# A change to a kernel

A Trainium2 kernel in raw Bass. Each change is traced through the code before it is run; then its result is given, and at the end why.

## The inputs

From the reference program:

~~~python
kernel_name = 'mk_lm_tower_d2_tok_ids512_r4_5a3b27'
~~~

The reference program's inputs, by name, type and shape:

~~~text
x: int32 [1, 2048]
L0_tok_conv_w: float32 [128, 8000, 3]
L0_attn_g: float32 [128]
L0_attn_W1: float32 [128, 128]
L0_attn_b1: float32 [128]
L0_attn_W2: float32 [128, 128]
L0_attn_b2: float32 [128]
L0_attn_dw_w: float32 [128, 128, 9]
L0_attn_dw_b: float32 [128]
L0_attn_pw_w: float32 [128, 128, 1]
L0_attn_pw_b: float32 [128]
L0_attn_Wi: float32 [128, 128]
L0_attn_bi: float32 [128]
L0_attn_Wr: float32 [128, 128]
L0_attn_br: float32 [128]
L0_attn_lam: float32 [128]
L0_attn_Wm1: float32 [128, 512]
L0_attn_bm1: float32 [512]
L0_attn_Wm2: float32 [512, 128]
L0_attn_bm2: float32 [128]
L0_ffn_Wg: float32 [128, 8]
L0_ffn_W1: float32 [8, 128, 128]
L0_ffn_b1: float32 [8, 128]
L0_ffn_W2: float32 [8, 128, 128]
L0_ffn_b2: float32 [8, 128]
L0_ffn_gamma: float32 [8, 128]
L0_ffn_beta: float32 [8, 128]
L1_attn_A: float32 [64, 64]
L1_attn_Bm: float32 [64, 128]
L1_attn_Cm: float32 [128, 64]
L1_attn_Dm: float32 [128, 128]
L1_attn_Wi: float32 [128, 128]
L1_attn_bi: float32 [128]
L1_attn_Wo: float32 [128, 128]
L1_attn_bo: float32 [128]
L1_attn_gamma: float32 [128]
L1_attn_beta: float32 [128]
L1_ffn_gate_w: float32 [16, 128]
L1_ffn_re_w1: float32 [16, 128, 512]
L1_ffn_re_b1: float32 [16, 512]
L1_ffn_re_w2: float32 [16, 512, 128]
L1_ffn_re_b2: float32 [16, 128]
L1_ffn_se_w1: float32 [2, 128, 512]
L1_ffn_se_b1: float32 [2, 512]
L1_ffn_se_w2: float32 [2, 512, 128]
L1_ffn_se_b2: float32 [2, 128]
~~~

## The kernel

This version passes the check below. Parts that the changes do not touch are left out, as marked.

~~~python
from contextlib import ExitStack
import concourse.bass as bass
from concourse import mybir
F32 = mybir.dt.float32
I32 = mybir.dt.int32
BF16 = mybir.dt.bfloat16
U32 = mybir.dt.uint32
ALU = mybir.AluOpType
ACT = mybir.ActivationFunctionType
AX = mybir.AxisListType
P = 128
T = 2048
NT = T // P
GT = 4
NG = NT // GT
GC = GT * P
TAPS0 = 3
K = 9
HALO = K // 2
MULT = 4
E0 = 8
E1 = 16
TOP1 = 4
SHARED = 2
ES = E1 + SHARED
FC = 4
NS = 64
LN_EPS = 1e-5
RMS_EPS = 1e-6
SQD = float(P) ** 0.5
SCAN_LEVELS = 7
POW_LEVELS = 4 + SCAN_LEVELS - 1
COLS = ["g", "b1", "b2", "dw_b", "pw_b", "bi", "br", "lam", "bm1_0", "bm1_1", "bm1_2", "bm1_3",
        "gamma", "beta"] + [f"moe_b1_{e}" for e in range(E0)]
ROW_BM2, ROW_BI, ROW_BO, ROW_B2, ROW_GAMMA = 0, 1, 2, 3, 3 + E0
ROWS = 3 + 2 * E0
FH = FC * P
XRING = 8
BODY = 2 * XRING
NACC = 4
RT = -(-(T * TOP1 // P + E1 - 1) // XRING) * XRING
LEAD = 2
GLEAD = 5
R_COMB = P
RW = P + E1
class BankQueue:
    def __init__(self, nc, ctx, name, banks, keys):
        self.banks = banks
        self.at = {key: n for n, key in enumerate(keys)}
        assert len(self.at) == len(keys)
        self.filled = ctx.enter_context(nc.semaphore(f"{name}_filled"))
        self.emptied = ctx.enter_context(nc.semaphore(f"{name}_emptied"))
        self.issued = 0
    def fill(self, pe, key):
        n = self.at[key]
        assert n == self.issued, (key, n, self.issued)
        self.issued += 1
        if n >= 2:
            pe.wait_ge(self.emptied, n - 1)
        return self.banks[n % 2]
    def full(self, eng, key):
        n = self.at[key]
        eng.wait_ge(self.filled, n + 1)
        return self.banks[n % 2]
    def taken(self, eng, key):
        eng.wait_ge(self.emptied, self.at[key] + 1)
def lm_tower_kernel(nc, ids, table, consts, cols, rows, attn_w, dw_w, wm1, wm2, moe_wg, moe_w1, moe_w2,
                    moe_beta, ssm_a, ssm_bT, ssm_c, ssm_d, ssm_wiT, ssm_woT, gate_wT, ffn_w1, ffn_w2, ffn_b1, ffn_b2,
                    consts_bf, slot_consts, rows_dram, sums_dram, out):
    with ExitStack() as ctx:
        def sb(name, shape, dt=F32):
            return ctx.enter_context(nc.sbuf_tensor(f"sb_{name}", shape, dt))
        def sem(name):
            return ctx.enter_context(nc.semaphore(name))
        ident = sb("ident", [P, P])
        iota = sb("iota", [P, E1])
        col = sb("col", [P, len(COLS)])
        row = sb("row", [P, ROWS * P])
        w_attn = sb("w_attn", [P, 5, P])
        w_conv = sb("w_conv", [P, K, P])
        b_conv = sb("b_conv", [P, 1])
        w_m1 = sb("w_m1", [P, MULT * P])
        w_m2 = sb("w_m2", [P, MULT, P])
        w_g0 = sb("w_g0", [P, E0])
        w_e1 = sb("w_e1", [P, E0, P])
        w_e2 = sb("w_e2", [P, E0, P])
        w_beta = sb("w_beta", [E0, P])
        w_a = sb("w_a", [NS, 2 * NS])
        w_bT = sb("w_bT", [P, NS])
        w_c = sb("w_c", [P, NS])
        w_d = sb("w_d", [P, P])
        w_iT = sb("w_iT", [P, P])
        w_oT = sb("w_oT", [P, P])
        w_g1 = sb("w_g1", [P, E1])
        w_b2 = sb("w_b2", [ES, P])
        w_sh1 = w_e1[:].rearrange("p e d -> p (e d)").rearrange("p (e f) -> p e f", e=SHARED)
        w_sh2 = w_e2[:].rearrange("p e d -> p (e d)").rearrange("p (e f) -> p e f", e=SHARED)
        b1T = sb("b1T", [P, ES * FC])
        tri = sb("tri", [P, P], BF16)
        ones = sb("ones", [P, P], BF16)
        numbers = sb("numbers", [P, NT + 1 + P + RT])
        id1, spare1 = numbers[:, 0:NT], numbers[:, NT:NT + 1]
        pos_no, tile_no = numbers[:, NT + 1:NT + 1 + P], numbers[:, NT + 1 + P:]
        def column(name):
            n = COLS.index(name)
            return col[:, n:n + 1]
        def spread_row(at, n=1):
            return row[:, at * P:(at + n) * P]
        tok = sb("tok", [P, NT + 2], I32)
        work = sb("work", [P, 8192])
        gathered = work[:, 0:(NT + 2) * TAPS0 * P].rearrange("p (j c) -> p j c", c=TAPS0 * P)
        h = sb("h", [P, NT, P])
        skip = sb("skip", [P, NT, P])
        x_row = sb("x_row", [P, NT, RW])
        xn = x_row[:, :, 0:P]
        xT = sb("xT", [P, NT * P])
        lpad = sb("lpad", [P, T + 2 * HALO])
        early = sb("early", [P, 4, T])
        gl, lx, rg, ig = (early[:, n, :] for n in range(4))
        late = sb("late", [P, 2, T])
        ra, rb = (late[:, n, :] for n in range(2))
        w_dw = late[:, 0, 0:K * P].rearrange("p (k c) -> p k c", c=P)
        zc = sb("zc", [P, 2, GC])
        sq = sb("sq", [P, 2, GC])
        bn = sb("bn", [P, NT, 6])
        mv = sb("mv", [P, NT, 2])
        std = sb("std", [P, NT])
        rstd = sb("rstd", [P, NT])
        nrm = sb("nrm", [P, NT])
        qs = sb("qs", [P, NT])
        lamv = sb("lamv", [P, 12])
        lg0 = sb("lg0", [P, NT, E0])
        top = sb("top", [P, NT, 8])
        topi = sb("topi", [P, NT, 8], U32)
        topf = sb("topf", [P, NT, 8])
        hot = sb("hot", [P, NT, E1])
        comb = sb("comb", [P, NT, ES])
        combT = sb("combT", [ES, NT * P])
        lg1 = sb("lg1", [P, NT, E1])
        sm = sb("sm", [P, 4, NT])
        ss = sb("ss", [P, NT, E0])
        sc = sb("sc", [P, NT, E0])
        wmean = sb("wmean", [P, 2 * E0])
        area_pow = sb("area_pow", [P, (POW_LEVELS + 1) * 2 * NS])
        area_q = sb("area_q", [P, NT * P])
        area_st = sb("area_st", [P, NT * P])
        powers = area_pow[0:NS, :].rearrange("s (k c) -> s k c", c=2 * NS)
        woC = sb("woC", [NS, P])
        woD = sb("woD", [P, P])
        qT = area_q[0:NS, :].rearrange("s (i c) -> s i c", c=P)
        st = area_st[0:NS, :].rearrange("s (i c) -> s i c", c=P)
        carry = sb("carry", [NS, P + 1])
        blank = sb("blank", [P, RW])
        choice = area_st[:, 0:TOP1 * NT * E1].rearrange("p (k i e) -> p k i e", k=TOP1, i=NT)
        chosen = sb("chosen", [P, NT, E1], BF16)
        rank = area_st[:, TOP1 * NT * E1:(TOP1 + 1) * NT * E1].rearrange("p (i e) -> p i e", i=NT)
        cnt = sb("cnt", [P, 6, E1])
        cnt_i = sb("cnt_i", [P, E1], I32)
        slot_f = sb("slot_f", [P, TOP1, NT])
        slot = sb("slot", [P, TOP1, NT], I32)
        past = area_pow[0:1, 0:RT * E1].rearrange("p (t e) -> p t e", e=E1)
        expert_f = sb("expert_f", [1, RT])
        expert_of = sb("expert_of", [1, RT], I32)
        spos = sb("spos", [P, TOP1, NT])
        stile = sb("stile", [P, TOP1, NT])
        slot_bits = sb("slot_bits", [P, TOP1, NT], I32)
        pos_hot = skip[:].rearrange("p (n k) c -> p n k c", k=TOP1)
        tile_hot = lpad[:, 0:4 * TOP1 * RT].rearrange("p (n k c) -> p n k c", n=4, k=TOP1)
        list_f = sb("list_f", [P, RT])
        unused = sb("unused", [P, RT])
        slot_list = sb("slot_list", [P, RT], I32)
        ids_in = sb("ids_in", [P, XRING], I32)
        xin = area_q[:, 0:XRING * RW].rearrange("p (n c) -> p n c", c=RW)
        xinT = area_q[:, XRING * RW:XRING * RW + 2 * P].rearrange("p (n c) -> p n c", c=P)
        yout = area_q[:, XRING * RW + 2 * P:XRING * RW + (2 + NACC) * P].rearrange("p (n c) -> p n c", c=P)
        w1_in = zc
        hT = sq[:].rearrange("p n (f c) -> p n f c", c=P)
        pst = ctx.enter_context(nc.psum_tensor("pst", [P, 8, GC], F32))
        bank = [pst[:, b, :] for b in range(8)]
        G, I = range(NG), range(NT)
        tr = BankQueue(nc, ctx, "transposed", bank[0:2],
                       [("xT_a", g) for g in G] + [("xT_b", g) for g in G] + [("xT_c", g) for g in G]
                       + [("combT0", g) for g in G] + [("xT_d", g) for g in G] + [("uT", g) for g in G]
                       + [("xT_e", g) for g in G] + [("list",)] + [("combT1", g) for g in G])
        ma = BankQueue(nc, ctx, "for_act", bank[2:4],
                       [("l2", g) for g in G] + [(w, c) for c in G for w in ("r", "i")]
                       + [("hid0", g, e) for g in G for e in range(E0)]
                       + [("hid1", g, e, f) for g in G for e in range(SHARED) for f in range(FC)])
        def ssm_keys(lo, hi):
            keys = []
            for i in range(lo, hi):
                keys += [("q", i)] + ([("pow", i)] if i < POW_LEVELS else [])
            return keys
        mv_keys = [("woC",), ("woD",)] + ssm_keys(0, NT // 2) + [("taps", n) for n in range(3)]
        mv_keys += [("l1", g) for g in G] + [("lx", c) for c in G] + ssm_keys(NT // 2, NT)
        mv_keys += [("wm1", g, m) for g in G for m in range(MULT)]
        mv_keys += [("state", i) for i in I] + [("carry", k) for k in range(SCAN_LEVELS)]
        mq = BankQueue(nc, ctx, "for_dve", bank[4:6], mv_keys)
        tm_keys = [("pT", g) for g in G] + [("out0", g) for g in G] + [("logit0", g) for g in G]
        tm_keys += [("y0", i, half) for i in range(2) for half in range(2)] + [("beta0", g) for g in G]
        tm_keys += [("y0", i, half) for i in range(2, NT) for half in range(2)]
        tm_keys += [("hm", g) for g in G] + [("y_ssm", g) for g in G] + [("logit1", g) for g in G]
        tm_keys += [("y1", 0), ("rank",), ("y1", 1), ("y1", 2), ("y1", 3)]
        tm_keys += [("b2", g) for g in G]
        tm = BankQueue(nc, ctx, "token_major", bank[6:8], tm_keys)
        ld_const = sem("ld_const")
        ld_ids = sem("ld_ids")
        ld_ssm = sem("ld_ssm")
        ld_attn = sem("ld_attn")
        ld_moe = sem("ld_moe")
        ld_rows = sem("ld_rows")
        ld_shared = sem("ld_shared")
        ld_w1 = sem("ld_w1")
        ld_w2 = sem("ld_w2")
        gathered_in = [sem(f"gathered_in{n}") for n in range(XRING)]
        blank_ready = sem("blank_ready")
        blank_stored = sem("blank_stored")
        rows_ready = sem("rows_ready")
        rows_stored = sem("rows_stored")
        pos_ready = sem("pos_ready")
        pos_hot_ready = sem("pos_hot_ready")
        tile_hot_ready = sem("tile_hot_ready")
        list_done = sem("list_done")
        ids_ready = sem("ids_ready")
        chosen_ready = sem("chosen_ready")
        slot_ready = sem("slot_ready")
        rx_filled, rx_emptied = sem("rx_filled"), sem("rx_emptied")
        rt_filled, rt_emptied = sem("rt_filled"), sem("rt_emptied")
        ry_filled, ry_emptied = sem("ry_filled"), sem("ry_emptied")
        summed = [sem(f"summed{a}") for a in range(NACC)]
        ld_sum = [sem(f"ld_sum{a}") for a in range(NACC)]
        dma_started = sem("dma_started")
        hid1_used = sem("hid1_used")
        total_ready = sem("total_ready")
        emb = [sem(f"emb{g}") for g in G]
        gate0 = sem("gate0")
        dve_step = sem("dve_step")
        pool_step = sem("pool_step")
        var_ready = sem("var_ready")
        std_ready = sem("std_ready")
# ... lines 241 to 265 left out
        X_A, X_B, X_C, X_D, X_U, X_E = (NG * n for n in range(6))
        V_A, V_C, V_D, V_U, V_E = (NG * n for n in range(5))
# ... lines 268 to 270 left out
        YR = 8
        def y_of(n):
            return early[:, 0:2, :].rearrange("p a (n c) -> p (a n) c", c=GC)[:, n % YR, :]
        def z_of(n):
            return early[:, 2:4, :].rearrange("p a (n c) -> p (a n) c", c=GC)[:, n % YR, :]
# ... lines 276 to 278 left out
        def routed_steps(eng, step, lead=LEAD):
            full = (RT - GLEAD - 1) // BODY
            for u in range(-lead, BODY):
                step(u, 0)
            with eng.Fori(1, full) as body:
                k = body * (BODY // XRING)
                for u in range(BODY):
                    step(u, k)
            for u in range(BODY * full, RT):
                step(u, 0)
        block = ctx.enter_context(nc.Block())
        @block.sync
        def _(sp):
# ... lines 292 to 311 left out
            sp.dma_start(rows_dram[T:T + P, :], blank[:]).then_inc(blank_stored, 16)
            for a in range(NACC):
                sp.dma_start(sums_dram[a].rearrange("(n p) c -> p n c", p=P),
                             blank[:, 0:P].unsqueeze(1).to_broadcast([P, NT + 1, P])).then_inc(blank_stored, 16)
# ... lines 316 to 322 left out
            sp.dma_start(rows_dram[0:T, :].rearrange("(p i) c -> p (i c)", i=NT),
                         x_row[:].rearrange("p i c -> p (i c)")).then_inc(rows_stored, 16)
            for a in range(NACC):
                sp.wait_ge(summed[a], 16 * (RT // NACC))
                if a == 0:
                    sp.wait_ge(ry_filled, RT)
# ... lines 329 to 334 left out
        def _(pool):
            steps = [0]
            def link(ins):
                steps[0] += 1
                ins.then_inc(pool_step, 1)
                pool.wait_ge(pool_step, steps[0])
# ... lines 341 to 377 left out
            pool.wait_ge(rows_stored, 16)
            pool.wait_ge(blank_stored, 16 * (1 + NACC))
            def gather_rows(n, k):
                pool.wait_ge(ids_ready, n + 1 + k * XRING)
                if n >= XRING or not isinstance(k, int):
                    pool.wait_ge(ry_emptied, n + 1 - XRING + k * XRING)
                pool.sem_inc(dma_started, 1)
                pool.indirect_dma_start(
                    out=xin[:, n % XRING, :], out_offset=None, in_=rows_dram,
                    in_offset=bass.IndirectOffsetOnAxis(ap=ids_in[:, n % XRING:n % XRING + 1], axis=0)
                    ).then_inc(gathered_in[n % XRING], 16)
            def add_rows(n, k):
                a = n % NACC
                pool.wait_ge(ry_emptied, n + 1 + k * XRING)
                if n >= NACC or not isinstance(k, int):
                    pool.wait_ge(summed[a], 16 * (n // NACC + k * (XRING // NACC)))
                pool.sem_inc(dma_started, 1)
                pool.indirect_dma_start(
                    out=sums_dram[a],
                    out_offset=bass.IndirectOffsetOnAxis(ap=ids_in[:, n % XRING:n % XRING + 1], axis=0),
                    in_=yout[:, a, :], in_offset=None, compute_op=ALU.add).then_inc(summed[a], 16)
            def step(s, k):
                if s + GLEAD < RT and s + GLEAD >= 0:
                    gather_rows(s + GLEAD, k)
                if s >= 0:
                    add_rows(s, k)
# ... lines 404 to 406 left out
            def root(first, g):
                s = slice(g * GT, (g + 1) * GT)
                act.wait_ge(var_ready, first + g + 1)
                if first == V_A:
                    nc.scalar.activation(nrm[:, s], mv[:, s, 1], ACT.Sqrt, scale=float(P))
                nc.scalar.activation(std[:, s], mv[:, s, 1], ACT.Sqrt, bias=eps_ln).then_inc(std_ready, 1)
            def take_xT(key, g, scale=None, bias=None):
                src = tr.full(act, (key, g))
                dst = xT[:, g * GC:(g + 1) * GC]
                if scale is None:
                    nc.scalar.copy(dst, src).then_inc(tr.emptied, 1)
                elif bias is None:
                    nc.scalar.activation(dst, src, ACT.Copy, scale=scale).then_inc(tr.emptied, 1)
                else:
                    nc.scalar.activation(dst, src, ACT.Identity, scale=scale, bias=bias).then_inc(tr.emptied, 1)
# ... lines 422 to 469 left out
            def hidden0(g, e):
                if g >= 2 and e == 0:
                    act.wait_ge(tm.filled, tm.at[("y0", (g - 1) * GT - 1, 1)] + 1)
                src = ma.full(act, ("hid0", g, e))
                nc.scalar.activation(hid0[:, g % 2, e, :], src, ACT.Relu,
                                     bias=column(f"moe_b1_{e}")).then_inc(ma.emptied, 1)
            def squares(i):
                for half in range(2):
                    tm.taken(act, ("y0", i, half))
                    y = y_of(2 * i + half)
                    for q in range(4):
                        e = 4 * half + q
                        ins = nc.scalar.activation(sq[:, half, q * P:(q + 1) * P], y[:, q * P:(q + 1) * P],
                                                   ACT.Square, accum_out=ss[:, i, e:e + 1])
                ins.then_inc(sq0_ready, 1)
                act.wait_ge(sq0_ready, i + 1)
                nc.scalar.activation(ss[:, i, :], ss[:, i, :], ACT.Sqrt, scale=1.0 / P,
                                     bias=eps_ln).then_inc(sd0_ready, 1)
# ... lines 488 to 514 left out
            def hidden1(g, e):
                n = g * SHARED + e
                if g and e < SHARED - 1:
                    act.wait_ge(hid1_used, g)
                elif g:
                    act.wait_ge(tm.filled, tm.at[("y1", g - 1)] + 1)
                for f in range(FC):
                    b = (E1 + e) * FC + f
                    src = ma.full(act, ("hid1", g, e, f))
                    nc.scalar.activation(hid1[:, n % 2, f, :], src, ACT.Gelu,
                                         bias=b1T[:, b:b + 1]).then_inc(ma.emptied, 1)
# ... lines 526 to 541 left out
            def step(s, k):
                n = s + 1
                if n < 0 or n >= RT:
                    return
                at = k * XRING + n
                act.wait_ge(rt_filled, at + 1)
                e = act.value_load(expert_of[0:1, bass.ds(at, 1)], min_val=0, max_val=E1 - 1)
                for f in range(FC):
                    ins = nc.scalar.activation(hT[:, n % 2, f, :], bank[4 + n % 2][:, f * P:(f + 1) * P],
                                               ACT.Gelu, bias=b1T[:, bass.ds(e * FC + f, 1)])
                ins.then_inc(rt_emptied, 1)
            routed_steps(act, step)
        @block.vector
        def _(dve):
            steps = [0]
            def mark(ins):
                steps[0] += 1
                ins.then_inc(dve_step, 1)
            def settle():
                dve.wait_ge(dve_step, steps[0])
            def link(ins):
                mark(ins)
                settle()
            def stats(src, g):
                for i in range(g * GT, (g + 1) * GT):
                    ins = nc.vector.bn_stats(bn[:, i, :], src[:, i, :])
                link(ins)
                for i in range(g * GT, (g + 1) * GT):
                    ins = nc.vector.bn_aggr(mv[:, i, :], bn[:, i, :])
                ins.then_inc(var_ready, 1)
# ... lines 572 to 584 left out
            def copy_out(queue, key, dst, rows=P, width=GC):
                src = queue.full(dve, key)
                nc.vector.tensor_copy(dst, src[0:rows, 0:width]).then_inc(queue.emptied, 1)
# ... lines 588 to 614 left out
            def ssm_copies(lo, hi):
                for i in range(lo, hi):
                    copy_out(mq, ("q", i), qT[:, i, :], NS, P)
                    if i < POW_LEVELS:
                        copy_out(mq, ("pow", i), powers[:, i + 1, :], NS, 2 * NS)
            def embed(g):
                s = slice(g * GT, (g + 1) * GT)
                dve.wait_ge(emb[g], 16 * ((GT + 2) if g == 0 else GT))
                if g == 0:
                    link(nc.vector.memset(gathered[0:1, 0, :], 0.0))
                link(nc.vector.tensor_tensor(h[:, s, :], gathered[:, g * GT:(g + 1) * GT, 0:P],
                                             gathered[:, g * GT + 1:(g + 1) * GT + 1, P:2 * P], ALU.add))
                link(nc.vector.tensor_tensor(h[:, s, :], h[:, s, :],
                                             gathered[:, g * GT + 2:(g + 1) * GT + 2, 2 * P:3 * P], ALU.add))
                stats(h, g)
            def norms_a(g):
                s = slice(g * GT, (g + 1) * GT)
                dve.wait_ge(std_ready, V_A + g + 1)
                link(nc.vector.reciprocal(rstd[:, s], std[:, s]))
                link(nc.vector.tensor_tensor(qs[:, s], nrm[:, s], rstd[:, s], ALU.mult))
                link(nc.vector.tensor_scalar(qs[:, s], qs[:, s], RMS_EPS, None, ALU.add))
                link(nc.vector.reciprocal(qs[:, s], qs[:, s]))
                link(nc.vector.scalar_tensor_tensor(out=qs[:, s], in0=qs[:, s], scalar=SQD, in1=rstd[:, s],
                                                    op0=ALU.mult, op1=ALU.mult))
                normalise(h, xn, V_A, g, scale=qs)
# ... lines 640 to 660 left out
            def centre_experts():
                dve.wait_ge(ld_moe, 96)
                link(nc.vector.tensor_reduce(wmean[:, 0:E0], w_e2[:], AX.X, ALU.add))
                link(nc.vector.tensor_reduce(wmean[:, E0:], spread_row(ROW_B2, E0).rearrange("p (e d) -> p e d", e=E0),
                                             AX.X, ALU.add))
                link(nc.vector.tensor_scalar(wmean[:], wmean[:], 1.0 / P, None, ALU.mult))
                for e in range(E0):
                    mark(nc.vector.tensor_scalar(w_e2[:, e, :], w_e2[:, e, :], wmean[:, e:e + 1], None, ALU.subtract))
                    b = spread_row(ROW_B2 + e)
                    ins = nc.vector.tensor_scalar(b, b, wmean[:, E0 + e:E0 + e + 1], None, ALU.subtract)
                ins.then_inc(centered, 1)
# ... lines 672 to 675 left out
            def recur(c):
                s = slice(c * GC, (c + 1) * GC)
                ma.taken(dve, ("i", c))
                link(nc.vector.tensor_tensor(ig[:, s], ig[:, s], lx[:, s], ALU.mult))
                dve.wait_ge(decay_ready, 3 * (c + 1))
                link(nc.vector.tensor_tensor(ig[:, s], ig[:, s], rb[:, s], ALU.mult))
                before = lx[:, c * GC - 1:c * GC] if c else 0.0
                link(nc.vector.tensor_tensor_scan(lx[:, s], ra[:, s], ig[:, s], before, ALU.mult, ALU.add))
# ... lines 684 to 716 left out
            def take_out0(g):
                s = slice(g * GT, (g + 1) * GT)
                dve.wait_ge(base_ready, g + 1)
                src = tm.full(dve, ("out0", g)).rearrange("p (i f) -> p i f", i=GT)
                nc.vector.tensor_tensor(h[:, s, :], src, h[:, s, :], ALU.add).then_inc(tm.emptied, 1)
                tm.taken(dve, ("out0", g))
                stats(h, g)
# ... lines 724 to 754 left out
            def one_hot(dst, tmp, k, weight, n, keep=None):
                out_ = dst if k == 0 else tmp
                io = iota[:, 0:n].unsqueeze(1).to_broadcast([P, NT, n])
                hit = out_ if keep is None else keep
                link(nc.vector.tensor_tensor(hit, io, topf[:, :, k:k + 1].to_broadcast([P, NT, n]), ALU.is_equal))
                link(nc.vector.tensor_tensor(out_, hit, weight.to_broadcast([P, NT, n]), ALU.mult))
                if k:
                    link(nc.vector.tensor_tensor(dst, dst, tmp, ALU.add))
            comb0 = comb[:, :, 0:E0]
            for k in range(2):
                one_hot(comb0, hot[:, :, 0:E0], k, sm[:, 2 + k, :].unsqueeze(2), E0)
            dve.sem_inc(comb0_ready, 1)
            def take_y(n):
                if n >= YR:
                    dve.wait_ge(sd0_ready, (n - YR) // 2 + 1)
                    dve.wait_ge(v0_ready, n - YR + 1)
                src = tm.full(dve, ("y0", n // 2, n % 2))
                nc.vector.tensor_tensor(y_of(n), src, spread_row(ROW_B2 + 4 * (n % 2), 4),
                                        ALU.add).then_inc(tm.emptied, 1)
            def add_tiles(i):
                dve.wait_ge(sd0_ready, i + 2)
                dve.wait_ge(v0_ready, 2 * (i + 2))
                link(nc.vector.reciprocal(sc[:, i:i + 2, :], ss[:, i:i + 2, :]))
                link(nc.vector.tensor_tensor(sc[:, i:i + 2, :], sc[:, i:i + 2, :], comb[:, i:i + 2, 0:E0], ALU.mult))
                for e in range(E0):
                    for t in (i, i + 1):
                        z = z_of(2 * t + e // 4)[:, (e % 4) * P:(e % 4 + 1) * P]
                        if e:
                            dve.wait_ge(dve_step, steps[0] - 1)
                        mark(nc.vector.scalar_tensor_tensor(out=h[:, t, :], in0=z, scalar=sc[:, t, e:e + 1],
                                                            in1=h[:, t, :], op0=ALU.mult, op1=ALU.add))
                    if e % 2 == 1 and i + 2 < NT:
                        take_y(2 * (i + 2) + e // 2)
                settle()
                dve.sem_inc(moe_ready, 2)
            for n in range(4):
                take_y(n)
            for g in G:
                s = slice(g * GT, (g + 1) * GT)
                src = tm.full(dve, ("beta0", g)).rearrange("p (i f) -> p i f", i=GT)
                nc.vector.tensor_tensor(h[:, s, :], src, h[:, s, :], ALU.add).then_inc(tm.emptied, 1)
            tm.taken(dve, ("beta0", NG - 1))
            for i in range(0, NT, 2):
                add_tiles(i)
                if i % GT:
                    stats(h, i // GT)
                elif i:
                    normalise(h, xn, V_D, i // GT - 1)
            normalise(h, xn, V_D, NG - 1)
            for g in G:
                s = slice(g * GT, (g + 1) * GT)
                src = tm.full(dve, ("hm", g)).rearrange("p (i f) -> p i f", i=GT)
                nc.vector.tensor_tensor(skip[:, s, :], src,
                                        spread_row(ROW_BI).unsqueeze(1).to_broadcast([P, GT, P]),
                                        ALU.add).then_inc(tm.emptied, 1)
                tm.taken(dve, ("hm", g))
                stats(skip, g)
            for g in G:
                normalise(skip, xn, V_U, g)
            for i in I:
                copy_out(mq, ("state", i), st[:, i, :], NS, P)
            mq.taken(dve, ("state", NT - 1))
            mark(nc.vector.tensor_copy(carry[:, 1:P + 1], st[:, NT - 1, :]))
            settle()
            dve.sem_inc(gate0_dve, 1)
            for k in range(SCAN_LEVELS):
                w = P - 2 ** k
                src = mq.full(dve, ("carry", k))
                nc.vector.tensor_tensor(carry[:, 1 + 2 ** k:P + 1], carry[:, 1 + 2 ** k:P + 1],
                                        src[0:NS, 0:w], ALU.add).then_inc(mq.emptied, 1)
                mq.taken(dve, ("carry", k))
            for g in G:
                s = slice(g * GT, (g + 1) * GT)
                dve.wait_ge(h2_base, g + 1)
                src = tm.full(dve, ("y_ssm", g)).rearrange("p (i f) -> p i f", i=GT)
                nc.vector.tensor_tensor(h[:, s, :], src, h[:, s, :], ALU.add).then_inc(tm.emptied, 1)
                tm.taken(dve, ("y_ssm", g))
                stats(h, g)
            def take_shared(g):
                s = slice(g * GT, (g + 1) * GT)
                src = tm.full(dve, ("y1", g)).rearrange("p (i f) -> p i f", i=GT)
                nc.vector.scalar_tensor_tensor(out=h[:, s, :], in0=src, scalar=1.0 / SHARED, in1=h[:, s, :],
                                               op0=ALU.mult, op1=ALU.add).then_inc(tm.emptied, 1)
            for g in G:
                normalise(h, xn, V_E, g)
            for g in G:
                src = tm.full(dve, ("logit1", g))[:, 0:GT * E1].rearrange("p (i e) -> p i e", i=GT)
                nc.vector.tensor_copy(lg1[:, g * GT:(g + 1) * GT, :], src).then_inc(tm.emptied, 1)
            tm.taken(dve, ("logit1", NG - 1))
            link(nc.vector.tensor_reduce(sm[:, 0, :], lg1[:], AX.X, ALU.max))
            nc.vector.tensor_tensor(lg1[:], lg1[:], sm[:, 0, :].unsqueeze(2).to_broadcast([P, NT, E1]),
                                    ALU.subtract).then_inc(exp1_dve, 1)
            dve.wait_ge(exp1_act, 1)
            link(nc.vector.tensor_reduce(sm[:, 1, :], lg1[:], AX.X, ALU.add))
            link(nc.vector.reciprocal(sm[:, 1, :], sm[:, 1, :]))
            link(nc.vector.tensor_tensor(lg1[:], lg1[:], sm[:, 1, :].unsqueeze(2).to_broadcast([P, NT, E1]),
                                         ALU.mult))
            for i in I:
                mark(nc.vector.max(top[:, i, :], lg1[:, i, :]))
            settle()
            for i in I:
                mark(nc.vector.max_index(topi[:, i, :], top[:, i, :], lg1[:, i, :]))
            settle()
            link(nc.vector.tensor_copy(topf[:], topi[:]))
            link(nc.vector.tensor_copy(sm[:, 2, :], top[:, :, 0]))
            nc.vector.tensor_tensor(top[:, :, 0:TOP1], top[:, :, 0:TOP1],
                                    sm[:, 2, :].unsqueeze(2).to_broadcast([P, NT, TOP1]),
                                    ALU.subtract).then_inc(exp1_dve, 1)
            dve.wait_ge(exp1_act, 2)
            link(nc.vector.tensor_reduce(sm[:, 3, :], top[:, :, 0:TOP1], AX.X, ALU.add))
            link(nc.vector.reciprocal(sm[:, 3, :], sm[:, 3, :]))
            link(nc.vector.tensor_tensor(top[:, :, 0:TOP1], top[:, :, 0:TOP1],
                                         sm[:, 3, :].unsqueeze(2).to_broadcast([P, NT, TOP1]), ALU.mult))
            comb1 = comb[:, :, 0:E1]
            for k in range(TOP1):
                one_hot(comb1, hot[:], k, top[:, :, k:k + 1], E1, choice[:, k])
            dve.sem_inc(comb1_ready, 1)
            link(nc.vector.tensor_tensor(hot[:], choice[:, 0], choice[:, 1], ALU.add))
            link(nc.vector.tensor_tensor(hot[:], hot[:], choice[:, 2], ALU.add))
            nc.vector.tensor_tensor(chosen[:], hot[:], choice[:, 3], ALU.add).then_inc(chosen_ready, 1)
            nc.vector.tensor_copy(x_row[:, :, R_COMB:], comb[:, :, 0:E1]).then_inc(rows_ready, 1)
            mark(nc.vector.memset(cnt[:, 5, :], 1.0))
            take_shared(0)
            src = tm.full(dve, ("rank",))
            mark(nc.vector.tensor_copy(rank[:], src[:, 0:NT * E1].rearrange("p (i e) -> p i e", i=NT)))
            nc.vector.tensor_scalar(cnt[:, 0, :], src[:, NT * E1:NT * E1 + E1], float(P - 1), None,
                                    ALU.add).then_inc(tm.emptied, 1)
            tm.taken(dve, ("rank",))
            link(nc.vector.tensor_copy(cnt_i[:], cnt[:, 0, :]))
            link(nc.vector.tensor_scalar(cnt_i[:], cnt_i[:], P.bit_length() - 1, None, ALU.arith_shift_right))
            link(nc.vector.tensor_copy(cnt[:, 1, :], cnt_i[:]))
            link(nc.vector.tensor_tensor_scan(cnt[:, 2, :], cnt[:, 5, :], cnt[:, 1, :], 0.0, ALU.mult, ALU.add))
            link(nc.vector.tensor_tensor(cnt[:, 3, :], cnt[:, 2, :], cnt[:, 1, :], ALU.subtract))
            link(nc.vector.tensor_scalar(cnt[:, 4, :], cnt[:, 3, :], float(P), None, ALU.mult))
            link(nc.vector.tensor_tensor(rank[:], rank[:], cnt[:, 4, :].unsqueeze(1).to_broadcast([P, NT, E1]),
                                         ALU.add))
            for k in range(TOP1):
                mark(nc.vector.tensor_tensor(choice[:, k], choice[:, k], rank[:], ALU.mult))
            settle()
            link(nc.vector.tensor_reduce(slot_f[:], choice[:], AX.X, ALU.add))
            link(nc.vector.tensor_copy(slot[:], slot_f[:]))
            link(nc.vector.tensor_scalar(slot_bits[:], slot[:], P.bit_length() - 1, None, ALU.arith_shift_right))
            mark(nc.vector.tensor_copy(stile[:], slot_bits[:]))
            settle()
            nc.vector.scalar_tensor_tensor(out=spos[:], in0=stile[:], scalar=-float(P), in1=slot_f[:],
                                           op0=ALU.mult, op1=ALU.add).then_inc(pos_ready, 1)
            dve.wait_ge(pos_ready, 1)
            for i in I:
                if i >= 4:
                    dve.wait_ge(list_done, i - 3)
                for k in range(TOP1 // 2, TOP1):
                    nc.vector.tensor_scalar(tile_hot[:, i % 4, k, :], tile_no, stile[:, k, i:i + 1],
                                            id1[:, i:i + 1], ALU.is_equal, ALU.mult)
                for k in range(TOP1):
                    ins = nc.vector.tensor_scalar(pos_hot[:, i % 4, k, :], pos_no, spos[:, k, i:i + 1], None,
                                                  ALU.is_equal)
                ins.then_inc(pos_hot_ready, 1)
                if i == 3:
                    take_shared(1)
            take_shared(2)
            link(nc.vector.tensor_tensor(past[:], tile_no[0:1, :].unsqueeze(2).to_broadcast([1, RT, E1]),
                                         cnt[0:1, 2, :].unsqueeze(1).to_broadcast([1, RT, E1]), ALU.is_ge))
            link(nc.vector.tensor_reduce(expert_f[:], past[:], AX.X, ALU.add))
            link(nc.vector.tensor_scalar(expert_of[:], expert_f[:], float(E1 - 1), None, ALU.min))
            tr.taken(dve, ("list",))
            link(nc.vector.tensor_scalar(unused[:], list_f[:], 0.0, spare1, ALU.is_equal, ALU.mult))
            link(nc.vector.scalar_tensor_tensor(out=list_f[:], in0=list_f[:], scalar=-1.0, in1=unused[:],
                                                op0=ALU.add, op1=ALU.add))
            nc.vector.tensor_copy(slot_list[:], list_f[:]).then_inc(slot_ready, 1)
            take_shared(3)
            for g in G:
                s = slice(g * GT, (g + 1) * GT)
                src = tm.full(dve, ("b2", g)).rearrange("p (i f) -> p i f", i=GT)
                nc.vector.tensor_tensor(h[:, s, :], src, h[:, s, :], ALU.add).then_inc(tm.emptied, 1)
            tm.taken(dve, ("b2", NG - 1))
            dve.wait_ge(slot_ready, 1)
            dve.wait_ge(ld_w1, 16)
            loaded = {}
            def expert(n, k):
                if (n, id(k)) not in loaded:
                    loaded[n, id(k)] = dve.value_load(expert_of[0:1, bass.ds(n + k * XRING, 1)],
                                                      min_val=0, max_val=E1 - 1)
                return loaded[n, id(k)]
            def step(s, k):
                n = s + LEAD
                if 0 <= n < RT:
                    e = expert(n, k)
                    if n >= 2 or not isinstance(k, int):
                        dve.wait_ge(rt_filled, n - 1 + k * XRING)
                    nc.vector.tensor_copy(w1_in[:, n % 2, :], w_e1_all[:, bass.ds(e * FH, FH)])
                    dve.wait_ge(rx_filled, n + 1 + k * XRING)
                    nc.vector.tensor_copy(xinT[:, n % 2, :], bank[n % 2][:, 0:P]).then_inc(rx_emptied, 1)
                n = s
                if n >= 0:
                    a = n % NACC
                    e = expert(n, k)
                    dve.wait_ge(ry_filled, n + 1 + k * XRING)
                    if n >= NACC or not isinstance(k, int):
                        dve.wait_ge(summed[a], 16 * (n // NACC + k * (XRING // NACC)))
                    nc.vector.tensor_scalar(yout[:, a, :], bank[6 + n % 2][:, 0:P],
                                            xin[:, n % XRING, bass.ds(e + R_COMB, 1)], None,
                                            ALU.mult).then_inc(ry_emptied, 1)
                n = s + GLEAD + 1
                if n < RT:
                    if n >= XRING or not isinstance(k, int):
                        dve.wait_ge(summed[n % NACC], 16 * (n // NACC - 1 + k * (XRING // NACC)))
                    nc.vector.tensor_copy(ids_in[:, n % XRING:n % XRING + 1],
                                          slot_list[:, bass.ds(n + k * XRING, 1)]).then_inc(ids_ready, 1)
            routed_steps(dve, step, GLEAD + 1)
            total = h[:].rearrange("p i d -> p (i d)")
            for a in range(NACC):
                dve.wait_ge(ld_sum[a], 16)
                ins = nc.vector.tensor_tensor(total, total, sum_in[a], ALU.add)
                if a < NACC - 1:
                    link(ins)
                else:
                    ins.then_inc(total_ready, 1)
        @block.tensor
        def _(pe):
            def mm(out_, lhsT, rhs, start=True, stop=True):
                return nc.tensor.matmul(out_, lhsT, rhs, start=start, stop=stop)
            def transpose_group(key, g, first):
                pe.wait_ge(x_ready, first + g + 1)
                dst = tr.fill(pe, (key, g))
                for j in range(GT):
                    ins = nc.tensor.transpose(dst[:, j * P:(j + 1) * P], xn[:, g * GT + j, :], ident[:])
                ins.then_inc(tr.filled, 1)
            pe.wait_ge(ld_ssm, 96)
            A, AT = w_a[:, 0:NS], w_a[:, NS:2 * NS]
            dst = mq.fill(pe, ("woC",))
            mm(dst[0:NS, 0:P], w_c[:], w_oT[:]).then_inc(mq.filled, 1)
            dst = mq.fill(pe, ("woD",))
            mm(dst[:, 0:P], w_d[:], w_oT[:]).then_inc(mq.filled, 1)
            def ssm_products(lo, hi):
                for i in range(lo, hi):
                    mq.taken(pe, ("q", i - 1) if i else ("woC",))
                    dst = mq.fill(pe, ("q", i))
                    mm(dst[0:NS, 0:P], A, qT[:, i - 1, :] if i else woC[:]).then_inc(mq.filled, 1)
                    if i < POW_LEVELS:
                        if i:
                            mq.taken(pe, ("pow", i - 1))
                        N, NT_ = (A, AT) if i == 0 else (powers[:, i, 0:NS], powers[:, i, NS:2 * NS])
                        dst = mq.fill(pe, ("pow", i))
                        mm(dst[0:NS, 0:NS], NT_, N)
                        mm(dst[0:NS, NS:2 * NS], N, NT_).then_inc(mq.filled, 1)
            ssm_products(0, NT // 2)
            pe.wait_ge(ld_const, 64)
            pe.wait_ge(ld_attn, 64)
            for n in range(3):
                dst = mq.fill(pe, ("taps", n))
                for k in range(4 * n, min(4 * n + 4, K)):
                    ins = mm(dst[:, (k - 4 * n) * P:(k - 4 * n + 1) * P], w_dw[:, k, :], w_attn[:, 2, :])
                if n == 2:
                    ins = mm(dst[:, P:P + 1], w_attn[:, 2, :], column("dw_b"))
                ins.then_inc(mq.filled, 1)
            for g in G:
                transpose_group("xT_a", g, X_A)
            for g in G:
                tr.taken(pe, ("xT_a", g))
                x = xT[:, g * GC:(g + 1) * GC]
                mm(mq.fill(pe, ("l1", g)), w_attn[:, 0, :], x).then_inc(mq.filled, 1)
                mm(ma.fill(pe, ("l2", g)), w_attn[:, 1, :], x).then_inc(ma.filled, 1)
            mq.taken(pe, ("l1", NG - 1))
            for c in range(NG + 1):
                for k in range(K):
                    if c < NG:
                        dst = mq.fill(pe, ("lx", c)) if k == 0 else dst
                        ins = mm(dst, w_conv[:, k, :], lpad[:, c * GC + k:c * GC + k + GC], k == 0, k == K - 1)
                    if c >= 1 and k == 2:
                        mq.taken(pe, ("lx", c - 1))
                        x = lx[:, (c - 1) * GC:c * GC]
                        mm(ma.fill(pe, ("r", c - 1)), w_attn[:, 4, :], x).then_inc(ma.filled, 1)
                        mm(ma.fill(pe, ("i", c - 1)), w_attn[:, 3, :], x).then_inc(ma.filled, 1)
                if c < NG:
                    ins.then_inc(mq.filled, 1)
            ssm_products(NT // 2, NT)
            for g in G:
                pe.wait_ge(prod_ready, g + 1)
                dst = tm.fill(pe, ("pT", g))
                for j in range(GT):
                    i = g * GT + j
                    ins = nc.tensor.transpose(dst[:, j * P:(j + 1) * P], rg[:, i * P:(i + 1) * P], ident[:])
                ins.then_inc(tm.filled, 1)
            for g in G:
                transpose_group("xT_b", g, X_B)
            for g in range(NG + 1):
                if g < NG:
                    tr.taken(pe, ("xT_b", g))
                if g >= 1:
                    dst = tm.fill(pe, ("out0", g - 1))
                for j in range(MULT):
                    if g < NG:
                        mm(mq.fill(pe, ("wm1", g, j)), w_m1[:, j * P:(j + 1) * P],
                           xT[:, g * GC:(g + 1) * GC]).then_inc(mq.filled, 1)
                    if g >= 1:
                        mq.taken(pe, ("wm1", g - 1, MULT - 1))
                        for m in range(MULT):
                            ins = mm(dst[:, j * P:(j + 1) * P], hidm[:, (g - 1) % 2, m, j * P:(j + 1) * P],
                                     w_m2[:, m, :], m == 0, m == MULT - 1)
                if g >= 1:
                    ins.then_inc(tm.filled, 1)
            for g in G:
                transpose_group("xT_c", g, X_C)
            pe.wait_ge(ld_moe, 96)
            for g in G:
                tr.taken(pe, ("xT_c", g))
                dst = tm.fill(pe, ("logit0", g))
                for j in range(GT):
                    i = g * GT + j
                    ins = mm(dst[:, j * E0:(j + 1) * E0], xT[:, i * P:(i + 1) * P], w_g0[:])
                ins.then_inc(tm.filled, 1)
            def combine_transposed(key, n, ready):
                pe.wait_ge(ready, 1)
                for g in G:
                    dst = tr.fill(pe, (key, g))
                    for j in range(GT):
                        ins = nc.tensor.transpose(dst[0:n, j * P:(j + 1) * P], comb[:, g * GT + j, 0:n], ident[:])
                    ins.then_inc(tr.filled, 1)
            def weighted_rows(key, ckey, n, w):
                for g in G:
                    tr.taken(pe, (ckey, g))
                    dst = tm.fill(pe, (key, g))
                    for j in range(GT):
                        i = g * GT + j
                        ins = mm(dst[:, j * P:(j + 1) * P], combT[0:n, i * P:(i + 1) * P], w[:])
                    ins.then_inc(tm.filled, 1)
            def hidden0(g, e):
                mm(ma.fill(pe, ("hid0", g, e)), w_e1[:, e, :], xT[:, g * GC:(g + 1) * GC]).then_inc(ma.filled, 1)
            def outputs0(i):
                for half in range(2):
                    dst = tm.fill(pe, ("y0", i, half))
                    for q in range(4):
                        e = 4 * half + q
                        ins = mm(dst[:, q * P:(q + 1) * P], hid0[:, (i // GT) % 2, e, (i % GT) * P:(i % GT + 1) * P],
                                 w_e2[:, e, :])
                    ins.then_inc(tm.filled, 1)
            for e in range(E0):
                hidden0(0, e)
            pe.wait_ge(centered, 1)
            for g in G:
                ma.taken(pe, ("hid0", g, E0 - 1))
                for j in range(GT):
                    outputs0(g * GT + j)
                    if g + 1 < NG:
                        hidden0(g + 1, 2 * j)
                        hidden0(g + 1, 2 * j + 1)
                    if g * GT + j == 1:
                        combine_transposed("combT0", E0, comb0_ready)
                        weighted_rows("beta0", "combT0", E0, w_beta)
            for g in G:
                transpose_group("xT_d", g, X_D)
            for g in G:
                tr.taken(pe, ("xT_d", g))
                dst = tm.fill(pe, ("hm", g))
                for j in range(GT):
                    i = g * GT + j
                    ins = mm(dst[:, j * P:(j + 1) * P], xT[:, i * P:(i + 1) * P], w_iT[:])
                ins.then_inc(tm.filled, 1)
            for g in G:
                transpose_group("uT", g, X_U)
            for i in I:
                if i % GT == 0:
                    tr.taken(pe, ("uT", i // GT))
                dst = mq.fill(pe, ("state", i))[0:NS, 0:P]
                ins = mm(dst, w_bT[:], xT[:, i * P:(i + 1) * P], True, i == 0)
                if i:
                    mq.taken(pe, ("state", i - 1))
                    ins = mm(dst, AT, st[:, i - 1, :], False, True)
                ins.then_inc(mq.filled, 1)
            pe.wait_ge(gate0_dve, 1)
            for k in range(SCAN_LEVELS):
                if k:
                    mq.taken(pe, ("carry", k - 1))
                w = P - 2 ** k
                mm(mq.fill(pe, ("carry", k))[0:NS, 0:w], powers[:, 4 + k, NS:2 * NS],
                   carry[:, 1:1 + w]).then_inc(mq.filled, 1)
            mq.taken(pe, ("carry", SCAN_LEVELS - 1))
            for g in G:
                dst = tm.fill(pe, ("y_ssm", g))
                for j in range(GT):
                    i = g * GT + j
                    d = dst[:, j * P:(j + 1) * P]
                    mm(d, xT[:, i * P:(i + 1) * P], woD[:], True, False)
                    mm(d, st[:, i, :], woC[:], False, False)
                    ins = mm(d, carry[:, 0:P], qT[:, i, :], False, True)
                ins.then_inc(tm.filled, 1)
            for g in G:
                transpose_group("xT_e", g, X_E)
            for g in G:
                tr.taken(pe, ("xT_e", g))
                dst = tm.fill(pe, ("logit1", g))
                for j in range(GT):
                    i = g * GT + j
                    ins = mm(dst[:, j * E1:(j + 1) * E1], xT[:, i * P:(i + 1) * P], w_g1[:])
                ins.then_inc(tm.filled, 1)
            def hidden1(g, e):
                for f in range(FC):
                    mm(ma.fill(pe, ("hid1", g, e, f)), w_sh1[:, e, f * P:(f + 1) * P],
                       xT[:, g * GC:(g + 1) * GC]).then_inc(ma.filled, 1)
            def ranks():
                pe.wait_ge(chosen_ready, 1)
                dst = tm.fill(pe, ("rank",))
                mm(dst[:, 0:NT * E1], tri[:], chosen[:].rearrange("p i e -> p (i e)"), True, False)
                for d in range(1, NT):
                    mm(dst[:, d * E1:NT * E1], ones[:], chosen[:, 0:NT - d, :].rearrange("p i e -> p (i e)"),
                       False, d == NT - 1)
                for i in I:
                    ins = mm(dst[:, NT * E1:(NT + 1) * E1], ones[:], chosen[:, i, :], i == 0, i == NT - 1)
                ins.then_inc(tm.filled, 1)
            def list_tiles(lo, hi):
                for i in range(lo, hi):
                    dst = tr.fill(pe, ("list",)) if i == 0 else tr.banks[tr.at[("list",)] % 2]
                    pe.wait_ge(pos_hot_ready, i + 1)
                    pe.wait_ge(tile_hot_ready, i + 1)
                    for k in range(TOP1):
                        ins = mm(dst[:, 0:RT], pos_hot[:, i % 4, k, :], tile_hot[:, i % 4, k, :],
                                 i == 0 and k == 0, i == NT - 1 and k == TOP1 - 1)
                    ins.then_inc(tr.filled if i == NT - 1 else list_done, 1)
# ... lines 1173 to 1202 left out
            def free(emptied, n, k):
                if n >= 2 or not isinstance(k, int):
                    pe.wait_ge(emptied, n - 1 + k * XRING)
# ... lines 1206 to 1230 left out
def kernel(**inputs):
# ... lines 1232 to 1247 left out
    numbers = np.concatenate([np.arange(T).reshape(P, NT) + 1, T + 1 + np.arange(P)[:, None],
                              np.tile(np.arange(P), (P, 1)), np.tile(np.arange(RT), (P, 1))], axis=1)
# ... lines 1250 to 1283 left out
    args = [nc.dram_tensor(f"in_{k}", a.shape, mybir.dt.from_np(a.dtype), kind="ExternalInput").ap()
            for k, a in arrays.items()]
    args.append(nc.dram_tensor("rows", (T + P, RW), F32, kind="Internal").ap())
    args.append([nc.dram_tensor(f"sums{a}", (T + P, P), F32, kind="Internal").ap() for a in range(NACC)])
    args.append(nc.dram_tensor("out", (1, T, P), F32, kind="ExternalOutput").ap())
# ... lines 1289 to 1292 left out
~~~

## The check

Each version is built for the chip and then run in the instruction-level simulator with its race detector on. The run must end, and the outputs must be finite and agree with the reference within bounds. A version can fail by a data race, a semaphore race, a deadlock, NaN or inf, wrong values, a read of memory that it has not written, or a refusal by the build. The simulator fills memory that was never written with NaN and refuses most reads of bytes that still belong to an earlier tile.

## Change 1, to the kernel above

~~~diff
--- before.py
+++ after.py
@@ -37,7 +37,7 @@
 FH = FC * P
 XRING = 8
 BODY = 2 * XRING
-NACC = 4
+NACC = 2
 RT = -(-(T * TOP1 // P + E1 - 1) // XRING) * XRING
 LEAD = 2
 GLEAD = 5
@@ -957,7 +957,7 @@
                 n = s + GLEAD + 1
                 if n < RT:
                     if n >= XRING or not isinstance(k, int):
-                        dve.wait_ge(summed[n % NACC], 16 * (n // NACC - 1 + k * (XRING // NACC)))
+                        dve.wait_ge(summed[n % NACC], 16 * (n // NACC + 1 + (k - 1) * (XRING // NACC)))
                     nc.vector.tensor_copy(ids_in[:, n % XRING:n % XRING + 1],
                                           slot_list[:, bass.ds(n + k * XRING, 1)]).then_inc(ids_ready, 1)
             routed_steps(dve, step, GLEAD + 1)
~~~

### Trace

1. The diff has two hunks.
 - Hunk 1 sets `NACC` from 4 to 2. It touches the width of `yout` in `area_q`, the `summed` and `ld_sum` lists, the `sums_dram` list, the clearing and final-sum loops, `blank_stored` counts, and each `n % NACC`, `n // NACC` and `XRING // NACC`.
 - Hunk 2 rewrites the wait in the vector engine's `step` before `ids_in` slot `n % XRING` is overwritten.

2. Constants. `T * TOP1 // P` is 64, plus 15 is 79, so `RT` is 80. `XRING // NACC` is now 4, and 80 and 8 both divide by 2. `yout` ends at `XRING*RW + 4*P` = 8*144 + 512 = 1664 columns of the 2048 in `area_q`. It shrinks, so nothing new is overlapped.

3. Clearing. The sync queue issues one `blank_stored` DMA for the rows and one per accumulator: 3 × 16 = 48. Pool waits for `16 * (1 + NACC)` = 48, the full total. `sums_dram` is built with `range(NACC)`, and each tensor of 2176 rows is cleared by 17 tiles. Closed by the Pool wait, which precedes every add.

4. Adds on one accumulator. Could two accumulating DMAs meet on the same row? The Trainium skill's DMA page warns that a write landing between an accumulate's read and its write is lost. `add_rows` waits `summed[a] >= 16 * (n // NACC + k * 4)`. For N = n + 8k this is 16·(N//2).
 - N=0 and N=1 do not wait; they use different tensors.
 - N=2 waits for 16, so add 0 has landed.
 - In the loop, body=1 and k=2, so n=0 gives N=16 and a wait of 128: adds 0..14 on the even accumulator are 8 adds.
 - N=79 waits for 624 = 39 adds.
 Each semaphore has at most one DMA in flight, so partial engine counts cannot mix with those of another DMA. Closed.

5. `yout` reuse. With two slots, slot N%2 was last read by add N-2. The vector engine waits `summed[a] >= 16·(N//2)` before writing, which includes add N-2. N=2: 16; N=23 (n=7, k=2): 16·(3+8)=176, and odd adds 1..21 number 11. Closed by that wait.

6. Hunk 2. Slot N%8 of `ids_in` was last read by gather N-8 and add N-8. Add N-8 is number (N-8)//2 + 1 = N//2 - 3 on accumulator N%2. The new expression is `n // 2 + 1 + (k - 1) * 4` = N//2 - 3.
 - N=8, k=0: 4 + 1 - 4 = 1, so 16: add 0. Correct.
 - Body=1, u=0, n=6, k=2: 3 + 1 + 4 = 8; N=22, N-8=14 is the eighth even add. Correct.
 - Last, N=79, k=0: 39 + 1 - 4 = 36; N-8=71 is the 36th odd add. Correct.
 The old form `n // NACC - 1` would have demanded N//2 - 1, that is add N-4; it was right only at four accumulators. Gather N-8 had finished too, since its result passes through `xin` into `yout` before `ry_emptied` releases add N-8.

7. Does the shorter ring close a cycle? The vector step s waits for add s-2 before `yout`, then, for ids s+6, for add s+6-8 = s-2 again: the same value. Pool's add s-2 needs `ry_emptied >= s-1`, given at vector step s-2, and its preceding gather s+3 needs ids s+3, given at vector step s-3, and `ry_emptied >= s-4`. All lie earlier in vector program order. Pool's add s needs add s-2 complete, a DMA already issued. At s=2: `yout` waits for add 0, which needs vector step 0 and gather 5, whose ids come at step -1. No cycle.

8. Operand form. `k` is `body * 2` in the loop, and `k - 1` subtracts a constant from a register expression. Other waits scale it and add constants. `body` starts at 1, so `k - 1` is at least 1 there. `full` is 74//16 = 4, so bodies 1..3, and the tail uses integers with `k` 0.

9. Tail. Sync waits `summed[a] >= 16 * 40` = 640; accumulator 0 receives N=0,2..78 and accumulator 1 N=1,3..79: 40 each. For a=0 it also waits `ry_filled >= 80`, before any later load on that queue. The vector loop adds `sum_in[0]` with `link`, then `sum_in[1]` raises `total_ready`. The definition of `sum_in` and its loads are left out; the printed uses are all per `a` in `range(NACC)`. Every add lands in one of the two tensors and both are summed; only fp32 order changes.

10. Weighing. The riskiest access is the overwrite of `ids_in` at N while add N-8 may read it; the wait of step 6 counts exactly that add, in prologue, loop and tail. `yout` with two slots is closed by step 5, and progress by step 7. What remains is the unprinted `sum_in` and the expression `k - 1`. The version is expected to pass.

Verdict before the run: it passes the check (chance of passing: 91 in 100).

### Result

The version passed the check.

## Why change 1 passed

A near version deadlocked:

~~~text
DeadlockException: Deadlock detected!
simulate(): machine quiescent with 6 timeline(s) still parked — deadlock:
  Core 0: PL waits for DVE, DVE waits for PL.
  The program has branches, so an instruction said to be still to come may never run.
  Core 0: PL is stuck at I-376 (EventSemaphore, just before kernel.py:385): ids_ready (Sem133) is 8 and must be >= 9. DVE I-5134 (TensorCopy, kernel.py:961) would add 1, but DVE is stuck at it; 39 more instructions would add to it.
[cut]
~~~

From that version to this one:

~~~diff
--- before.py
+++ after.py
@@ -958,5 +958,5 @@
                 if n < RT:
                     if n >= XRING or not isinstance(k, int):
-                        dve.wait_ge(summed[n % NACC], 16 * (n // NACC - 1 + k * (XRING // NACC)))
+                        dve.wait_ge(summed[n % NACC], 16 * (n // NACC + 1 + (k - 1) * (XRING // NACC)))
                     nc.vector.tensor_copy(ids_in[:, n % XRING:n % XRING + 1],
                                           slot_list[:, bass.ds(n + k * XRING, 1)]).then_inc(ids_ready, 1)
~~~

The tightest place is reuse of `ids_in` slot N % 8. The vector engine may overwrite it only after add N-8, the last reader, has landed, yet it must not wait for an add that needs the new index first. With `NACC` 2, add N-8 is completion N//2 - 3 on its accumulator. The new `n // NACC + 1 + (k - 1) * (XRING // NACC)` gives exactly that: 16 at N=8, for add 0.

The near version kept `n // NACC - 1 + k * (XRING // NACC)`. At N=8 it asks 48, meaning adds 0, 2 and 4. Pool's `step` runs gather 8 in step 3 and add 4 only in step 4. Gather 8 waits for nine `ids_ready` increments, and the ninth is the very `tensor_copy` being held.

The message shows this: `ids_ready` is 8, must be >= 9, and DVE is stuck at the TensorCopy that would add 1. The `summed` value it waits on is not printed in the message; 48 follows from the code. At `NACC` 4 the old form gave 16 at N=8, so it protected the passing kernel. The rule comes from the code: add N-8 must have landed before the overwrite, and the count must not name an add that itself sits behind the held write.

The trace in hindsight. The forecast was right. Step 6 decided it: it derived N//2 - 3 and checked N=8, 22 and 79, which recount to 16·1, 16·8 and 16·36. It also saw that the old form would demand add N-4, which is the near version's fault, though it did not follow that to a deadlock. Step 7 closed the new form's progress. The recounts 1664, 48, 128, 176, 624 and 640 hold. Step 9 rested on the left-out `sum_in`, and step 8 left `k - 1` as a register expression to the builder; the simulator run settles both for the check, not for a chip (not run).

To carry over. When the number of accumulators changes under a fixed index ring, rederive each semaphore count from the exact earlier DMA it must cover: too high a count can wait for an add that itself sits behind the held write.
